# A change to a kernel

A Trainium2 kernel in raw Bass. Each change is traced through the code before it is run; then its result is given, and at the end why.

## The inputs

From the reference program:

~~~python
kernel_name = 'mk_adj_resnorm_d4_adj_r2_c7b944'
~~~

The reference program's inputs, by name, type and shape:

~~~text
x: float32 [4096, 128]
adj: float32 [4096, 4096]
L0_gnn_W_msg: float32 [128, 128]
L0_gnn_b_msg: float32 [128]
L0_gnn_W_ih: float32 [384, 128]
L0_gnn_W_hh: float32 [384, 128]
L0_gnn_b_ih: float32 [384]
L0_gnn_b_hh: float32 [384]
L1_gnn_embed: float32 [128, 128]
L1_gnn_layer: float32 [256, 128]
L1_gnn_embed_bias: float32 [128]
L1_gnn_layer_bias: float32 [128]
L2_gnn_H_v: float32 [128, 1]
L3_gnn_v_node_feats: float32 [4096, 128]
L3_gnn_uv_W1: float32 [128, 128]
L3_gnn_uv_b1: float32 [128]
L3_gnn_uv_W2: float32 [128, 128]
L3_gnn_uv_b2: float32 [128]
L3_gnn_uv_W3: float32 [128, 128]
L3_gnn_uv_b3: float32 [128]
L3_gnn_vu_W1: float32 [128, 128]
L3_gnn_vu_b1: float32 [128]
L3_gnn_vu_W2: float32 [128, 128]
L3_gnn_vu_b2: float32 [128]
L3_gnn_vu_W3: float32 [128, 128]
L3_gnn_vu_b3: float32 [128]
~~~

## The kernel

This version passes the check below. Parts that the changes do not touch are left out, as marked.

~~~python
import concourse.bass as bass
from concourse import mybir
from contextlib import ExitStack
FP32 = mybir.dt.float32
ALU = mybir.AluOpType
ACT = mybir.ActivationFunctionType
AX = mybir.AxisListType
N, F = 4096, 128
P = 128
TILES = N // P
BW = 512
BLOCKS = N // BW
QT = BW // P
CHUNKS = TILES // QT
NEG = -1e9
EPS = 1e-7
MAX_TANH = 1.0 - 1e-6
LN_EPS = 1e-5
SLOPE = 0.01
GRU, HYPER, ATTN, MLP0, ROUNDS = 0, 1, 2, 3, 5
PASSES = MLP0 + ROUNDS
SMALL = {GRU: 6, HYPER: 6, ATTN: 1}
GROUPS, TURN_BUFS = TILES // QT, 4
HALF_ROW = N // 2
LOWEST = -3.0e38
(W_MSG, W_IH, W_HH, W_EMBED, W_TOP, W_BOT, W_UV, W_VU, W_ALL) = (0, 1, 4, 7, 8, 9, 10, 13, 16)
(C_MSG, C_IH, C_HH, C_UV, C_VU, C_ALL) = (0, 1, 4, 7, 9, 11)
R_EMBED, R_LAYER, R_HV, R_UV, R_VU, R_ALL = range(6)
class Steps:
    def __init__(self, engine, sem):
        self.engine, self.sem, self.n = engine, sem, 0
    def count(self, instruction):
        self.n += 1
        instruction.then_inc(self.sem, 1)
    def wait(self):
        self.engine.wait_ge(self.sem, self.n)
    def then(self, instruction):
        self.count(instruction)
        self.wait()
    def restart(self):
        self.engine.sem_clear(self.sem)
        self.n = 0
def small_before(layer, b):
    at = {GRU: 0, HYPER: SMALL[GRU] * BLOCKS, ATTN: (SMALL[GRU] + SMALL[HYPER]) * BLOCKS,
          PASSES - 1: (SMALL[GRU] + SMALL[HYPER] + SMALL[ATTN]) * BLOCKS}[layer]
    return b * SMALL.get(layer, 1) + at
def build(nc, adj, adj_rows, x_nodes, x_feats, weights, columns, rows, out):
    with ExitStack() as ctx:
        def sb(name, *shape):
            return ctx.enter_context(nc.sbuf_tensor(name, [P, *shape], FP32))
        def sem(name):
            return ctx.enter_context(nc.semaphore(name))
        ring = sb("ring", CHUNKS, QT, BW)
        nodes = [sb(f"nodes{i}", TILES, F) for i in range(4)]
        x_in, x_gru, lifted, top_part = nodes
        x_hyper, x_attn = x_gru, lifted
        rounds = [x_attn, x_in, x_gru, x_in, x_gru]
        written = [x_in, x_gru, x_in, x_gru, None]
        xT = sb("xT", N)
        w = sb("w", W_ALL, P)
        cols = sb("cols", C_ALL)
        bias_rz = sb("bias_rz", 2)
        brow = sb("brow", R_ALL, F)
        ident = sb("ident", P)
        ones = sb("ones", P)
        x_sq = sb("x_sq", TILES)
        bias_sq = sb("bias_sq", 2)
        aggT = sb("aggT", BW)
        sqT = sb("sqT", BW)
        t = [sb(f"t{i}", BW) for i in range(6)]
        score_row = xT
        mask = sb("mask", 2, HALF_ROW)
        turned = [sb(f"turned{i}", BW) for i in range(TURN_BUFS)]
        half_max = sb("half_max", 2)
        row_max = sb("row_max", 2, QT)
        minus_max = sb("minus_max", QT)
        half_sum = sb("half_sum", 2, 2, QT)
        stats = sb("stats", QT, 6)
        mv = sb("mv", QT, 2)
# ... lines 80 to 82 left out
        acc = ctx.enter_context(nc.psum_tensor("acc", [P, 2, BW], FP32))
        epi = ctx.enter_context(nc.psum_tensor("epi", [P, 6, BW], FP32))
        e = [epi[:, i, :] for i in range(6)]
        adj_loaded = [sem(f"adj_loaded{c}") for c in range(CHUNKS)]
        adj_used = sem("adj_used")
        params_loaded = sem("params_loaded")
        feats_loaded = sem("feats_loaded")
        consts_ready = sem("consts_ready")
        bias_ready = sem("bias_ready")
        agg_copied = sem("agg_copied")
        mm_done = sem("mm_done")
        act_part = sem("act_part")
        dve_part = sem("dve_part")
# ... lines 96 to 102 left out
        nodes_ready = sem("nodes_ready")
        hidden_lin = sem("hidden_lin")
        score_ready = sem("score_ready")
        masked = sem("masked")
        scaled = sem("scaled")
        logits_ready = sem("logits_ready")
        probs_ready = sem("probs_ready")
        probs_turned = sem("probs_turned")
        turn_copied = sem("turn_copied")
        out_ready, out_stored = sem("out_ready"), sem("out_stored")
        dve_steps, pool_steps = sem("dve_steps"), sem("pool_steps")
        SLOTS = {GRU: 5, HYPER: 2, ATTN: 0}
        def mm_before(p, b):
            per = [SLOTS.get(k, 3) for k in range(PASSES)]
            return b * per[p] + sum(per[:p]) * BLOCKS
        block = ctx.enter_context(nc.Block())
        @block.sync
        def _(sp):
            sp.dma_start(w[:, :, :], weights).then_inc(params_loaded, 16)
            sp.dma_start(cols[:, :], columns).then_inc(params_loaded, 16)
            sp.dma_start(brow[:, :, :].rearrange("p r f -> p (r f)"),
                         rows.to_broadcast([P, R_ALL * F])).then_inc(params_loaded, 16)
            def load(g, b, c, first=False):
                if not first:
                    sp.wait_ge(adj_used, (g - 1) * CHUNKS + c + 1)
                sp.dma_start(ring[:, c, :, :], adj[b, c]).then_inc(adj_loaded[c], 16)
            def load_rows(g, b, c):
                sp.wait_ge(adj_used, (g - 1) * CHUNKS + c + 1)
                sp.dma_start(ring[:, c, :, :].rearrange("p q w -> p (q w)"),
                             adj_rows[b, c // 2, :, c % 2, :]).then_inc(adj_loaded[c], 16)
            sp.dma_start(x_in[:, 0:QT, :], x_nodes[:, 0:QT, :]).then_inc(feats_loaded, 16)
            for c in range(CHUNKS):
                load(0, 0, c, first=True)
                if c == 0:
                    sp.dma_start(x_in[:, QT:, :], x_nodes[:, QT:, :]).then_inc(feats_loaded, 16)
            sp.dma_start(xT[:, :], x_feats).then_inc(feats_loaded, 16)
            for p in range(PASSES):
                with sp.Fori(0 if p else 1, BLOCKS) as b:
                    for c in range(CHUNKS):
                        (load_rows if p == ATTN else load)(b + p * BLOCKS, b, c)
            sp.wait_ge(out_stored, 16 * BLOCKS)
        @block.gpsimd
        def _(pool):
            steps = Steps(pool, pool_steps)
            steps.then(nc.gpsimd.memset(ident[:, :], 0.0))
            nc.gpsimd.affine_select(out=ident[:, :], in_=ident[:, :], compare_op=ALU.not_equal,
                                    fill=1.0, base=0, pattern=[[-1, P]],
                                    channel_multiplier=1).then_inc(consts_ready, 1)
            nc.gpsimd.memset(ones[:, :], 1.0).then_inc(consts_ready, 1)
            def store(b):
                pool.wait_ge(out_ready, b + 1)
                nc.gpsimd.dma_start(out[:, bass.ds(b * QT, QT), :],
                                    top_part[:, bass.ds(b * QT, QT), :]).then_inc(out_stored, 16)
            pool.wait_ge(score_ready, BLOCKS)
            with pool.Fori(0, BLOCKS) as b:
                for k in range(QT):
                    pool.wait_ge(masked, b * QT + (k + 1))
                    half = ring[:, 2 * k + 1, :, :].rearrange("p q w -> p (q w)")
                    nc.gpsimd.tensor_tensor(half, half, score_row[:, HALF_ROW:],
                                            ALU.mult).then_inc(scaled, 1)
            with pool.Fori(0, BLOCKS) as b:
                store(b)
        @block.tensor
        def _(pe):
            def mm(o, lhsT, rhs, start=True, stop=True):
                return nc.tensor.matmul(o, lhsT, rhs, start=start, stop=stop)
            def weight(k):
                return w[:, k, :]
            def gru_msg(b):
                pe.wait_ge(agg_copied, b + 1)
                mm(e[0][:, :], weight(W_MSG), aggT[:, :]).then_inc(mm_done, 1)
            def gru_gates(b):
                pe.wait_ge(act_part, b * 2 + 1)
                feats = xT[:, bass.ds(b * BW, BW)]
                for g in range(2):
                    mm(e[1 + g][:, :], weight(W_IH + g), t[0][:, :], stop=False)
                    mm(e[1 + g][:, :], weight(W_HH + g), feats, start=False)
                mm(e[3][:, :], weight(W_IH + 2), t[0][:, :])
                mm(e[4][:, :], weight(W_HH + 2), feats).then_inc(mm_done, 1)
            def to_nodes(dst, src, done):
                for q in range(QT):
                    last = nc.tensor.transpose(dst[:, q * P:(q + 1) * P],
                                               src[:, q * P:(q + 1) * P], ident[:, :])
                last.then_inc(done, 1)
            def gru_turn(b):
                pe.wait_ge(dve_part, b + 1)
                to_nodes(e[5], t[3], mm_done)
            def gru_turn_back(b):
                pe.wait_ge(ln_out, b + 1)
                to_nodes(e[0], t[4], mm_done)
            def gru_embed(b):
                pe.wait_ge(act_part, b * 2 + 2)
                for k, o in ((W_EMBED, e[1]), (W_TOP, e[2])):
                    for q in range(QT):
                        s = slice(q * P, (q + 1) * P)
                        last = mm(o[:, s], t[5][:, s], weight(k))
                last.then_inc(mm_done, 1)
            def hyper_out(b):
                pe.wait_ge(agg_copied, b + (BLOCKS + 1))
                for q in range(QT):
                    s = slice(q * P, (q + 1) * P)
                    mm(e[0][:, s], aggT[:, s], weight(W_BOT))
                for q in range(QT):
                    last = mm(e[1][:, q:q + 1], sqT[:, q * P:(q + 1) * P], ones[:, 0:1])
                last.then_inc(mm_done, 1)
            def hyper_score(b):
                pe.wait_ge(dve_part, b + (BLOCKS + 1))
                to_nodes(e[2], t[4], mm_done)
            def mlp_slots(r):
                k = (W_UV, W_VU)[r % 2]
                n = r * BLOCKS
                def first(b):
                    pe.wait_ge(agg_copied, b + (MLP0 * BLOCKS + n + 1))
                    mm(e[0][:, :], weight(k), aggT[:, :]).then_inc(mm_done, 1)
                def second(b):
                    pe.wait_ge(dve_part, 2 * b + (2 * BLOCKS + 2 * n + 1))
                    mm(e[1][:, :], weight(k + 1), t[0][:, :]).then_inc(mm_done, 1)
                def third(b):
                    pe.wait_ge(dve_part, 2 * b + (2 * BLOCKS + 2 * n + 2))
                    for q in range(QT):
                        s = slice(q * P, (q + 1) * P)
                        last = mm(e[2][:, s], t[1][:, s], weight(k + 2))
                    last.then_inc(mm_done, 1)
                return {0: first, 2: second, 4: third}
            slots = [{0: gru_msg, 1: gru_gates, 3: gru_turn, 5: gru_turn_back, 6: gru_embed},
                     {0: hyper_out, 6: hyper_score}, {}]
            slots += [mlp_slots(r) for r in range(ROUNDS)]
            def run_slot(p, b, c):
                if c in slots[p]:
                    slots[p][c](b)
            def aggregate(p, value, b, bank, before, first=False):
                g = b + p * BLOCKS
                for c in range(CHUNKS):
                    if p and first:
                        pe.wait_ge(nodes_ready, (p - 1) * BLOCKS + c + 1)
                    pe.wait_ge(adj_loaded[c], g * 16 + 16)
                    for q in range(QT):
                        j = c * QT + q
                        last = mm(acc[:, bank, :], value[:, j, :], ring[:, c, q, :],
                                  start=j == 0, stop=j == TILES - 1)
                    last.then_inc(adj_used, 1)
                    if before:
                        run_slot(*before, c)
            def attend(b, bank):
                def turn(k, g):
                    n = k * GROUPS + g
                    if g % (GROUPS // 2) == 0:
                        pe.wait_ge(probs_ready, b * (2 * QT) + (2 * k + 2 * g // GROUPS + 1))
                    if not (first and n < TURN_BUFS):
                        pe.wait_ge(turn_copied, b * (QT * GROUPS) + (n - TURN_BUFS + 1))
                    row = ring[:, 2 * k:2 * k + 2, :, :].rearrange("p c q w -> p (c q w)")
                    for q in range(QT):
                        j = g * QT + q
                        last = nc.tensor.transpose(e[g % TURN_BUFS][:, q * P:(q + 1) * P],
                                                   row[:, j * P:(j + 1) * P], ident[:, :])
                    last.then_inc(probs_turned, 1)
                def aggregate_group(k, g):
                    n = k * GROUPS + g
                    pe.wait_ge(turn_copied, b * (QT * GROUPS) + (n + 1))
                    for q in range(QT):
                        j = g * QT + q
                        last = mm(acc[:, bank, k * P:(k + 1) * P],
                                  turned[g % TURN_BUFS][:, q * P:(q + 1) * P],
                                  x_hyper[:, j, :], start=j == 0, stop=j == TILES - 1)
                    if g % (GROUPS // 2) == GROUPS // 2 - 1:
                        last.then_inc(adj_used, 1)
                first = isinstance(b, int) and b == 0
                every = [(k, g) for k in range(QT) for g in range(GROUPS)]
                for n, (k, g) in enumerate(every):
                    turn(k, g)
                    if n:
                        aggregate_group(*every[n - 1])
                aggregate_group(*every[-1])
            pe.wait_ge(params_loaded, 48)
            pe.wait_ge(consts_ready, 2)
            pe.wait_ge(feats_loaded, 48)
            for p in range(PASSES):
                value = [x_in, lifted, x_hyper, *rounds][p]
                if p == ATTN:
                    for c in range(CHUNKS):
                        run_slot(HYPER, BLOCKS - 1, c)
                    attend(0, 0)
                    with pe.Fori(0, (BLOCKS - 2) // 2) as i:
                        for k in (1, 2):
                            attend(i * 2 + k, k % 2)
                    attend(BLOCKS - 1, (BLOCKS - 1) % 2)
                    continue
                aggregate(p, value, 0, 0, (p - 1, BLOCKS - 1) if p else None, first=True)
                with pe.Fori(0, (BLOCKS - 2) // 2) as i:
                    for k in (1, 2):
                        aggregate(p, value, i * 2 + k, k % 2, (p, i * 2 + (k - 1)))
                aggregate(p, value, BLOCKS - 1, (BLOCKS - 1) % 2, (p, BLOCKS - 2))
            for c in range(CHUNKS):
                run_slot(PASSES - 1, BLOCKS - 1, c)
        @block.scalar
        def _(act):
            def aggregated(p, b):
                act.wait_ge(adj_used, (b + p * BLOCKS) * CHUNKS + CHUNKS)
            def temps_free(p, b):
                if 0 < p < PASSES - 1:
                    act.wait_ge(nodes_ready, b + p * BLOCKS)
                elif not isinstance(b, int):
                    act.wait_ge(nodes_ready if p == 0 else out_ready, b)
            def small(layer, b, k, func):
                act.wait_ge(small_asked, small_before(layer, b) + k)
                nc.scalar.activation(s_out[:, :], s_in[:, :], func).then_inc(small_done, 1)
            def gru(b):
                aggregated(GRU, b)
                nc.scalar.activation(aggT[:, :], acc[:, b % 2, :], ACT.Copy).then_inc(agg_copied, 1)
                temps_free(GRU, b)
                act.wait_ge(mm_done, mm_before(GRU, b) + 1)
                nc.scalar.activation(t[0][:, :], e[0][:, :], ACT.Relu,
                                     bias=cols[:, C_MSG:C_MSG + 1]).then_inc(act_part, 1)
                act.wait_ge(mm_done, mm_before(GRU, b) + 2)
                for g in range(2):
                    last = nc.scalar.activation(t[1 + g][:, :], e[1 + g][:, :], ACT.Sigmoid,
                                                bias=bias_rz[:, g:g + 1])
                last.then_inc(gate_rz, 1)
                act.wait_ge(gate_lin, b + 1)
                nc.scalar.activation(t[3][:, :], t[1][:, :], ACT.Tanh,
                                     bias=cols[:, C_IH + 2:C_IH + 3]).then_inc(gate_new, 1)
                small(GRU, b, 1, ACT.Sqrt)
                act.wait_ge(ln_out, b + 1)
                nc.scalar.activation(x_gru[:, bass.ds(b * QT, QT), :].rearrange("p q f -> p (q f)"),
                                     t[4][:, :], ACT.Copy)
                act.wait_ge(mm_done, mm_before(GRU, b) + 4)
                nc.scalar.activation(t[5][:, :], e[0][:, :], ACT.Copy).then_inc(act_part, 1)
                act.wait_ge(mm_done, mm_before(GRU, b) + 5)
                nc.scalar.activation(t[0][:, :], e[1][:, :], ACT.Copy).then_inc(w_copied, 1)
                nc.scalar.activation(top_part[:, bass.ds(b * QT, QT), :].rearrange("p q f -> p (q f)"),
                                     e[2][:, :], ACT.Copy).then_inc(top_copied, 1)
                for k, func in enumerate((ACT.Sqrt, ACT.Ln, ACT.Tanh, ACT.Sqrt, ACT.Ln)):
                    small(GRU, b, k + 2, func)
            def hyper(b):
                aggregated(HYPER, b)
                nc.scalar.activation(aggT[:, :], acc[:, b % 2, :], ACT.Copy)
                nc.scalar.activation(sqT[:, :], acc[:, b % 2, :], ACT.Square).then_inc(agg_copied, 1)
                for k, func in enumerate((ACT.Sqrt, ACT.Tanh, ACT.Sqrt, ACT.Ln, ACT.Tanh, ACT.Sqrt)):
                    small(HYPER, b, k + 1, func)
                act.wait_ge(mm_done, mm_before(HYPER, b) + 2)
                nc.scalar.activation(score_row[:, bass.ds(b * BW, BW)], e[2][:, :],
                                     ACT.Copy).then_inc(score_ready, 1)
            def exponentials(b, k, h):
                b, k = (b + 1, 0) if k == QT else (b, k)
                act.wait_ge(logits_ready, b * QT + (k + 1))
                half = ring[:, 2 * k + h, :, :].rearrange("p q w -> p (q w)")
                nc.scalar.activation(half, half, ACT.Exp, bias=minus_max[:, k:k + 1],
                                     accum_out=half_sum[:, b % 2, h, k:k + 1])\
                    .then_inc(probs_ready, 1)
            def attn(b, last=False):
                for k in range(QT):
                    for g in range(GROUPS):
                        act.wait_ge(probs_turned, (b * QT + k) * GROUPS + (g + 1))
                        nc.scalar.activation(turned[g % TURN_BUFS][:, :], e[g % TURN_BUFS][:, :],
                                             ACT.Copy).then_inc(turn_copied, 1)
                        if g in (1, 5) and not (last and k == QT - 1):
                            exponentials(b, k + 1, g // (GROUPS // 2))
                    if k == 1 and not (isinstance(b, int) and b == 0):
                        small(ATTN, b - 1, 1, ACT.Sqrt)
            def mlp(r, b):
                p = MLP0 + r
                aggregated(p, b)
                nc.scalar.activation(aggT[:, :], acc[:, b % 2, :], ACT.Copy).then_inc(agg_copied, 1)
                temps_free(p, b)
                for k in range(2):
                    act.wait_ge(mm_done, mm_before(p, b) + (k + 1))
                    c = (C_UV, C_VU)[r % 2] + k
                    nc.scalar.activation(t[2 + k][:, :], e[k][:, :], ACT.Identity,
                                         bias=cols[:, c:c + 1]).then_inc(hidden_lin, 1)
                if p == PASSES - 1:
                    small(p, b, 1, ACT.Sqrt)
            act.wait_ge(params_loaded, 48)
            act.wait_ge(bias_ready, 1)
            gru(0)
            with act.Fori(1, BLOCKS) as b:
                gru(b)
            with act.Fori(0, BLOCKS) as b:
                hyper(b)
            for h in range(2):
                exponentials(0, 0, h)
            attn(0)
            with act.Fori(1, BLOCKS - 1) as b:
                attn(b)
            attn(BLOCKS - 1, last=True)
            small(ATTN, BLOCKS - 1, 1, ACT.Sqrt)
            for r in range(ROUNDS - 1):
                with act.Fori(0, BLOCKS) as b:
                    mlp(r, b)
            mlp(ROUNDS - 1, 0)
            with act.Fori(1, BLOCKS) as b:
                mlp(ROUNDS - 1, b)
        @block.vector
        def _(dve):
            v = nc.vector
            steps = Steps(dve, dve_steps)
            then = steps.then
            row = [sc[:, k, :] for k in range(24)]
            A, B, C, R, Q = row[:5]
            HALF = slice(0, QT)
            REST = slice(QT, 2 * QT)
            def at(buffer, b):
                return buffer[:, bass.ds(b * QT, QT), :]
            def tiles(x):
                return x[:, :].rearrange("p (q f) -> p q f", q=QT)
            def per_row(x):
                return x.unsqueeze(2).to_broadcast([P, QT, F])
            def per_feature(k):
                return brow[:, k, :].unsqueeze(1).to_broadcast([P, QT, F])
            def tt(o, a, b, op):
                return v.tensor_tensor(o, a, b, op)
            def ts(o, a, s1, s2, op0, op1=None):
                return v.tensor_scalar(o, a, s1, s2, op0, *([op1] if op1 is not None else []))
            def stt(o, a, s, b, op0, op1):
                return v.scalar_tensor_tensor(o, a, s, b, op0, op1)
            def ask(layer, b, k, instruction):
                instruction.then_inc(small_asked, 1)
                dve.wait_ge(small_done, small_before(layer, b) + k)
            def layernorm(y, o, layer, b, k, done):
                for q in range(QT):
                    last = v.bn_stats(stats[:, q, :], y[:, q, :])
                then(last)
                for q in range(QT):
                    last = v.bn_aggr(mv[:, q, :], stats[:, q, :])
                then(last)
                ask(layer, b, k, ts(s_in[:, HALF], mv[:, :, 1], LN_EPS, None, ALU.add))
                then(v.reciprocal(row[5], s_out[:, HALF]))
                for q in range(QT):
                    last = ts(o[:, q, :], y[:, q, :], mv[:, q, 0:1], row[5][:, q:q + 1],
                              ALU.subtract, ALU.mult)
                done(last)
# ... lines 433 to 471 left out
            def moved(y, o, scratch, bias):
                tt(tiles(o), tiles(y), per_row(A), ALU.mult)
                then(tt(tiles(scratch), per_feature(bias), per_row(B), ALU.mult))
                then(tt(o[:, :], o[:, :], scratch[:, :], ALU.add))
            def gru(b):
                feats = xT[:, bass.ds(b * BW, BW)]
                dve.wait_ge(gate_rz, b + 1)
                then(stt(t[1][:, :], e[4][:, :], cols[:, C_HH + 2:C_HH + 3], t[1][:, :],
                         ALU.add, ALU.mult))
                tt(t[1][:, :], t[1][:, :], e[3][:, :], ALU.add).then_inc(gate_lin, 1)
                dve.wait_ge(gate_new, b + 1)
                then(tt(t[1][:, :], feats, t[3][:, :], ALU.subtract))
                then(tt(t[1][:, :], t[1][:, :], t[2][:, :], ALU.mult))
                then(tt(t[1][:, :], t[1][:, :], t[3][:, :], ALU.add))
                tt(t[3][:, :], feats, t[1][:, :], ALU.add).then_inc(dve_part, 1)
                dve.wait_ge(mm_done, mm_before(GRU, b) + 3)
                layernorm(tiles(e[5]), tiles(t[4]), GRU, b, 1, lambda i: i.then_inc(ln_out, 1))
                dve.wait_ge(w_copied, b + 1)
                dve.wait_ge(ln_out, b + 1)
                tt(t[5][:, :], t[4][:, :], t[4][:, :], ALU.mult)
                tt(t[2][:, :], t[0][:, :], t[0][:, :], ALU.mult)
                then(tt(tiles(t[3]), tiles(t[0]), per_feature(R_EMBED), ALU.mult))
                v.tensor_reduce(s_in[:, HALF], tiles(t[5]), AX.X, ALU.add)
                v.tensor_reduce(R, tiles(t[3]), AX.X, ALU.add)
                then(v.tensor_reduce(Q, tiles(t[2]), AX.X, ALU.add))
                v.tensor_copy(x_sq[:, bass.ds(b * QT, QT)], s_in[:, HALF])
                ask(GRU, b, 2, v.tensor_copy(s_in[:, REST], Q))
                norm, root = row[17], row[18]
                ts(norm, s_out[:, HALF], EPS, None, ALU.max)
                then(v.tensor_copy(root, s_out[:, REST]))
                atanh_over(norm, C, GRU, b, 3)
                mobius(t[0], root, 0, GRU, b, 4)
                moved(t[0], t[1], t[2], R_EMBED)
                then(tt(t[2][:, :], t[1][:, :], t[1][:, :], ALU.mult))
                v.tensor_reduce(s_in[:, HALF], tiles(t[2]), AX.X, ALU.add).then_inc(small_asked, 1)
                dve.wait_ge(small_done, small_before(GRU, b) + 5)
                then(ts(norm, s_out[:, HALF], EPS, None, ALU.max))
                atanh_over(norm, C, GRU, b, 6)
                tt(at(lifted, b), tiles(t[1]), per_row(C), ALU.mult).then_inc(nodes_ready, 1)
            def hyper(b):
                dve.wait_ge(mm_done, mm_before(HYPER, b) + 1)
                qa, na, beta, root = row[17], row[18], row[19], row[20]
                v.tensor_copy(qa, e[1][:, 0:QT])
# ... lines 515 to 520 left out
                then(tt(qa, qa, beta, ALU.mult))
                dve.wait_ge(top_copied, b + 1)
                tt(tiles(t[0]), tiles(t[0]), at(top_part, b), ALU.add)
                then(tt(qa, qa, beta, ALU.mult))
# ... lines 525 to 536 left out
                layernorm(tiles(t[1]), tiles(t[2]), HYPER, b, 6, then)
                v.tensor_copy(at(x_hyper, b), tiles(t[2])).then_inc(nodes_ready, 1)
                then(tt(tiles(t[3]), tiles(t[2]), per_feature(R_HV), ALU.mult))
                then(v.tensor_reduce(row[0], tiles(t[3]), AX.X, ALU.add))
                v.tensor_copy(tiles(t[4]), per_row(row[0])).then_inc(dve_part, 1)
            def logits(b, k):
                for h in (1, 0):
                    dve.wait_ge(adj_loaded[2 * k + h], b * 16 + (ATTN * BLOCKS + 1) * 16)
                    half = ring[:, 2 * k + h, :, :].rearrange("p q w -> p (q w)")
                    got = ts(mask[:, h, :], half, 0.0, NEG, ALU.is_equal, ALU.mult)
                    if h:
                        got.then_inc(masked, 1)
                    else:
                        then(got)
                        then(tt(half, half, score_row[:, 0:HALF_ROW], ALU.mult))
                top = row_max[:, b % 2, k:k + 1]
                for h in range(2):
                    half = ring[:, 2 * k + h, :, :].rearrange("p q w -> p (q w)")
                    then(v.tensor_tensor_reduce(
                        out=half, in0=half, in1=mask[:, h, :], scale=1.0, scalar=LOWEST,
                        op0=ALU.add, op1=ALU.max, accum_out=half_max[:, h:h + 1]))
                    if h == 0:
                        dve.wait_ge(scaled, b * QT + (k + 1))
                        then(ts(top, half_max[:, 0:1], 1.0, None, ALU.mult))
                then(ts(top, half_max[:, 1:2], half_max[:, 0:1], None, ALU.max))
                ts(minus_max[:, k:k + 1], row_max[:, b % 2, k:k + 1], -1.0, None,
                   ALU.mult).then_inc(logits_ready, 1)
            def attn_norm(b):
                dve.wait_ge(adj_used, b * CHUNKS + (ATTN * BLOCKS + 1) * CHUNKS)
                total, neighbours = row[17], row[18]
                then(tt(total, half_sum[:, b % 2, 0, :], half_sum[:, b % 2, 1, :], ALU.add))
                ts(neighbours, row_max[:, b % 2, :], NEG, None, ALU.is_gt)
                then(v.reciprocal(total, total))
                then(tt(total, total, neighbours, ALU.mult))
                then(tt(tiles(t[3]), tiles(acc[:, b % 2, :]), per_row(total), ALU.mult))
                tt(tiles(t[3]), tiles(t[3]), at(x_hyper, b), ALU.add).then_inc(agg_copied, 1)
                dve.wait_ge(agg_copied, b + (ATTN * BLOCKS + 1))
                layernorm(tiles(t[3]), at(x_attn, b), ATTN, b, 1,
                          lambda i: i.then_inc(nodes_ready, 1))
            def attn(b, before=None):
                for k in range(QT):
                    logits(b, k)
                    if k == 2 and before is not None:
                        attn_norm(before)
            def leaky(o, x):
                return stt(o, x, SLOPE, x, ALU.mult, ALU.max)
            def mlp(r, b):
                p = MLP0 + r
                for k in range(2):
                    dve.wait_ge(hidden_lin, 2 * b + (2 * r * BLOCKS + k + 1))
                    leaky(t[k][:, :], t[2 + k][:, :]).then_inc(dve_part, 1)
                dve.wait_ge(mm_done, mm_before(p, b) + 3)
                then(tt(tiles(t[4]), tiles(e[2]), per_feature((R_UV, R_VU)[r % 2]), ALU.add))
                if p < PASSES - 1:
                    leaky(at(written[r], b), tiles(t[4])).then_inc(nodes_ready, 1)
                else:
                    then(leaky(t[5][:, :], t[4][:, :]))
                    then(tt(tiles(t[5]), tiles(t[5]), at(x_attn, b), ALU.add))
                    layernorm(tiles(t[5]), at(top_part, b), p, b, 1,
                              lambda i: i.then_inc(out_ready, 1))
            dve.wait_ge(params_loaded, 48)
            v.tensor_tensor(bias_rz[:, :], cols[:, C_IH:C_IH + 2], cols[:, C_HH:C_HH + 2], ALU.add)
            v.memset(s_in[:, :], 1.0)
            for k, r in enumerate((R_EMBED, R_LAYER)):
                then(tt(t[k][:, 0:F], brow[:, r, :], brow[:, r, :], ALU.mult))
                last = v.tensor_reduce(bias_sq[:, k:k + 1], t[k][:, 0:F], AX.X, ALU.add)
            last.then_inc(bias_ready, 1)
            dve.wait_ge(bias_ready, 1)
            dve.wait_ge(feats_loaded, 48)
            with dve.Fori(0, BLOCKS) as b:
                steps.restart()
                gru(b)
            with dve.Fori(0, BLOCKS) as b:
                steps.restart()
                hyper(b)
            dve.wait_ge(score_ready, BLOCKS)
            steps.restart()
            attn(0)
            with dve.Fori(1, BLOCKS) as b:
                steps.restart()
                attn(b, b - 1)
            steps.restart()
            attn_norm(BLOCKS - 1)
            for r in range(ROUNDS):
                with dve.Fori(0, BLOCKS) as b:
                    steps.restart()
                    mlp(r, b)
def kernel(x, adj, L0_gnn_W_msg, L0_gnn_b_msg, L0_gnn_W_ih, L0_gnn_W_hh, L0_gnn_b_ih, L0_gnn_b_hh,
           L1_gnn_embed, L1_gnn_layer, L1_gnn_embed_bias, L1_gnn_layer_bias, L2_gnn_H_v,
           L3_gnn_v_node_feats, L3_gnn_uv_W1, L3_gnn_uv_b1, L3_gnn_uv_W2, L3_gnn_uv_b2,
           L3_gnn_uv_W3, L3_gnn_uv_b3, L3_gnn_vu_W1, L3_gnn_vu_b1, L3_gnn_vu_W2, L3_gnn_vu_b2,
           L3_gnn_vu_W3, L3_gnn_vu_b3):
    import numpy as np
    import concourse.bacc as bacc
    from concourse.bass_utils import run_bass_kernel_spmd
    def a(v):
        return np.asarray(v)
    adj_blocks = a(adj).reshape(BLOCKS, BW, CHUNKS, QT, P).transpose(0, 2, 4, 3, 1)
    adj_rows = a(adj).reshape(BLOCKS, QT, P, 2, HALF_ROW)
    xs = a(x)
    weights = np.concatenate(
        [a(L0_gnn_W_msg).T, a(L0_gnn_W_ih).T, a(L0_gnn_W_hh).T, a(L1_gnn_embed),
         a(L1_gnn_layer)[:F], a(L1_gnn_layer)[F:], a(L3_gnn_uv_W1), a(L3_gnn_uv_W2),
         a(L3_gnn_uv_W3), a(L3_gnn_vu_W1), a(L3_gnn_vu_W2), a(L3_gnn_vu_W3)], axis=1)
    columns = np.stack(
        [a(L0_gnn_b_msg), *a(L0_gnn_b_ih).reshape(3, F), *a(L0_gnn_b_hh).reshape(3, F),
         a(L3_gnn_uv_b1), a(L3_gnn_uv_b2), a(L3_gnn_vu_b1), a(L3_gnn_vu_b2)], axis=1)
    rows = np.concatenate([a(L1_gnn_embed_bias), a(L1_gnn_layer_bias), a(L2_gnn_H_v)[:, 0],
                           a(L3_gnn_uv_b3), a(L3_gnn_vu_b3)])[None, :]
    arrays = {
        "adj": adj_blocks, "adj_rows": adj_rows, "x_nodes": xs.reshape(TILES, P, F).transpose(1, 0, 2),
        "x_feats": xs.T, "weights": weights.reshape(F, W_ALL, P), "columns": columns, "rows": rows,
    }
    arrays = {f"in_{k}": np.ascontiguousarray(v) for k, v in arrays.items()}
    nc = bacc.Bacc("TRN2", target_bir_lowering=False, num_devices=1)
    args = [nc.dram_tensor(k, v.shape, FP32, kind="ExternalInput").ap() for k, v in arrays.items()]
    args.append(nc.dram_tensor("out", (P, TILES, F), FP32, kind="ExternalOutput").ap())
    build(nc, *args)
    r = run_bass_kernel_spmd(nc, [arrays], core_ids=[0])
    return np.ascontiguousarray(np.asarray(r.results[0]["out"]).transpose(1, 0, 2)).reshape(N, F)
~~~

## The check

Each version is built for the chip and then run in the instruction-level simulator with its race detector on. The run must end, and the outputs must be finite and agree with the reference within bounds. A version can fail by a data race, a semaphore race, a deadlock, NaN or inf, wrong values, a read of memory that it has not written, or a refusal by the build. The simulator fills memory that was never written with NaN and refuses most reads of bytes that still belong to an earlier tile.

## Change 1, to the kernel above

~~~diff
--- before.py
+++ after.py
@@ -2,6 +2,7 @@
 from concourse import mybir
 from contextlib import ExitStack
 FP32 = mybir.dt.float32
+FP32R = mybir.dt.float32r
 ALU = mybir.AluOpType
 ACT = mybir.ActivationFunctionType
 AX = mybir.AxisListType
@@ -23,6 +24,8 @@
 GROUPS, TURN_BUFS = TILES // QT, 4
 HALF_ROW = N // 2
 LOWEST = -3.0e38
+HALF_QT, PART_BUFS = QT // 2, 4
+ACT_STAGES, DVE_STAGES = {1: 0, 2: 1, 4: 2, 6: 3}, {2: 0, 4: 1, 6: 2}
 (W_MSG, W_IH, W_HH, W_EMBED, W_TOP, W_BOT, W_UV, W_VU, W_ALL) = (0, 1, 4, 7, 8, 9, 10, 13, 16)
 (C_MSG, C_IH, C_HH, C_UV, C_VU, C_ALL) = (0, 1, 4, 7, 9, 11)
 R_EMBED, R_LAYER, R_HV, R_UV, R_VU, R_ALL = range(6)
@@ -51,12 +54,30 @@
         def sem(name):
             return ctx.enter_context(nc.semaphore(name))
         ring = sb("ring", CHUNKS, QT, BW)
-        nodes = [sb(f"nodes{i}", TILES, F) for i in range(4)]
-        x_in, x_gru, lifted, top_part = nodes
-        x_hyper, x_attn = x_gru, lifted
-        rounds = [x_attn, x_in, x_gru, x_in, x_gru]
-        written = [x_in, x_gru, x_in, x_gru, None]
-        xT = sb("xT", N)
+        def sb_at(name, *shape):
+            tensor = sb(name, *shape)
+            size = 4
+            for n in shape:
+                size *= n
+            return tensor, nc.sbuf_base - size
+        x_in, x_in_at = sb_at("x_in", TILES, F)
+        x_gru, x_gru_at = sb_at("x_gru", TILES, F)
+        x_hyper = x_gru
+        lifted = sb("lifted", TILES, F)
+        x_attn = lifted
+        top_part, top_part_at = sb_at("top_part", TILES, F)
+        xT, xT_at = sb_at("xT", N)
+        work, work_at = sb_at("work", 4, HALF_ROW)
+        def over(name, offset, *shape):
+            return nc.alloc_sbuf_tensor_at(name, [P, *shape], FP32R, offset=offset)
+        split = [(over("value_hi0", x_in_at, TILES, F), over("value_lo0", top_part_at, TILES, F)),
+                 (over("value_hi1", x_gru_at, TILES, F), over("value_lo1", xT_at, TILES, F))]
+        part_size = 4 * HALF_QT * BW
+        adj_hi = [over(f"adj_hi{i}", work_at + i * part_size, HALF_QT, BW)
+                  for i in range(PART_BUFS)]
+        adj_lo = [over(f"adj_lo{i}", work_at + (PART_BUFS + i) * part_size, HALF_QT, BW)
+                  for i in range(PART_BUFS)]
+        result = x_gru
         w = sb("w", W_ALL, P)
         cols = sb("cols", C_ALL)
         bias_rz = sb("bias_rz", 2)
@@ -69,8 +90,8 @@
         sqT = sb("sqT", BW)
         t = [sb(f"t{i}", BW) for i in range(6)]
         score_row = xT
-        mask = sb("mask", 2, HALF_ROW)
-        turned = [sb(f"turned{i}", BW) for i in range(TURN_BUFS)]
+        mask = work[:, 0:2, :]
+        turned = [work[:, 2 + i // QT, (i % QT) * BW:(i % QT + 1) * BW] for i in range(TURN_BUFS)]
         half_max = sb("half_max", 2)
         row_max = sb("row_max", 2, QT)
         minus_max = sb("minus_max", QT)
@@ -86,7 +107,7 @@
         adj_loaded = [sem(f"adj_loaded{c}") for c in range(CHUNKS)]
         adj_used = sem("adj_used")
         params_loaded = sem("params_loaded")
-        feats_loaded = sem("feats_loaded")
+        nodes_loaded, feats_loaded = sem("nodes_loaded"), sem("feats_loaded")
         consts_ready = sem("consts_ready")
         bias_ready = sem("bias_ready")
         agg_copied = sem("agg_copied")
@@ -109,6 +130,8 @@
         probs_ready = sem("probs_ready")
         probs_turned = sem("probs_turned")
         turn_copied = sem("turn_copied")
+        hi_ready = sem("hi_ready")
+        lo_ready = sem("lo_ready")
         out_ready, out_stored = sem("out_ready"), sem("out_stored")
         dve_steps, pool_steps = sem("dve_steps"), sem("pool_steps")
         SLOTS = {GRU: 5, HYPER: 2, ATTN: 0}
@@ -126,20 +149,29 @@
                 if not first:
                     sp.wait_ge(adj_used, (g - 1) * CHUNKS + c + 1)
                 sp.dma_start(ring[:, c, :, :], adj[b, c]).then_inc(adj_loaded[c], 16)
+            def load_again(r, b, c):
+                sp.wait_ge(lo_ready, ((b + r * BLOCKS - 1) * CHUNKS + c + 1) * 2)
+                sp.dma_start(ring[:, c, :, :], adj[b, c]).then_inc(adj_loaded[c], 16)
             def load_rows(g, b, c):
                 sp.wait_ge(adj_used, (g - 1) * CHUNKS + c + 1)
                 sp.dma_start(ring[:, c, :, :].rearrange("p q w -> p (q w)"),
                              adj_rows[b, c // 2, :, c % 2, :]).then_inc(adj_loaded[c], 16)
-            sp.dma_start(x_in[:, 0:QT, :], x_nodes[:, 0:QT, :]).then_inc(feats_loaded, 16)
+            sp.dma_start(x_in[:, 0:QT, :], x_nodes[:, 0:QT, :]).then_inc(nodes_loaded, 16)
             for c in range(CHUNKS):
                 load(0, 0, c, first=True)
                 if c == 0:
-                    sp.dma_start(x_in[:, QT:, :], x_nodes[:, QT:, :]).then_inc(feats_loaded, 16)
+                    sp.dma_start(x_in[:, QT:, :], x_nodes[:, QT:, :]).then_inc(nodes_loaded, 16)
             sp.dma_start(xT[:, :], x_feats).then_inc(feats_loaded, 16)
-            for p in range(PASSES):
+            for p in range(MLP0):
                 with sp.Fori(0 if p else 1, BLOCKS) as b:
                     for c in range(CHUNKS):
                         (load_rows if p == ATTN else load)(b + p * BLOCKS, b, c)
+            for c in range(CHUNKS):
+                load(MLP0 * BLOCKS, 0, c)
+            for r in range(ROUNDS):
+                with sp.Fori(0 if r else 1, BLOCKS) as b:
+                    for c in range(CHUNKS):
+                        load_again(r, b, c)
             sp.wait_ge(out_stored, 16 * BLOCKS)
         @block.gpsimd
         def _(pool):
@@ -152,7 +184,7 @@
             def store(b):
                 pool.wait_ge(out_ready, b + 1)
                 nc.gpsimd.dma_start(out[:, bass.ds(b * QT, QT), :],
-                                    top_part[:, bass.ds(b * QT, QT), :]).then_inc(out_stored, 16)
+                                    result[:, bass.ds(b * QT, QT), :]).then_inc(out_stored, 16)
             pool.wait_ge(score_ready, BLOCKS)
             with pool.Fori(0, BLOCKS) as b:
                 for k in range(QT):
@@ -243,6 +275,26 @@
                     last.then_inc(adj_used, 1)
                     if before:
                         run_slot(*before, c)
+            def aggregate_split(r, b, bank, before, first=False):
+                g = b + (MLP0 + r) * BLOCKS
+                hi, lo = split[r % 2]
+                for c in range(CHUNKS):
+                    if first:
+                        pe.wait_ge(nodes_ready, (MLP0 + r - 1) * BLOCKS + c + 1)
+                    for h in range(2):
+                        pe.wait_ge(lo_ready, ((b + r * BLOCKS) * CHUNKS + c) * 2 + (h + 1))
+                        slot = (2 * c + h) % PART_BUFS
+                        for q in range(HALF_QT):
+                            j = c * QT + h * HALF_QT + q
+                            mm(acc[:, bank, :], hi[:, j, :], adj_hi[slot][:, q, :],
+                               start=j == 0, stop=False)
+                            mm(acc[:, bank, :], hi[:, j, :], adj_lo[slot][:, q, :],
+                               start=False, stop=False)
+                            last = mm(acc[:, bank, :], lo[:, j, :], adj_hi[slot][:, q, :],
+                                      start=False, stop=j == TILES - 1)
+                    last.then_inc(adj_used, 1)
+                    if before:
+                        run_slot(*before, c)
             def attend(b, bank):
                 def turn(k, g):
                     n = k * GROUPS + g
@@ -275,9 +327,9 @@
                 aggregate_group(*every[-1])
             pe.wait_ge(params_loaded, 48)
             pe.wait_ge(consts_ready, 2)
-            pe.wait_ge(feats_loaded, 48)
+            pe.wait_ge(nodes_loaded, 32)
+            pe.wait_ge(feats_loaded, 16)
             for p in range(PASSES):
-                value = [x_in, lifted, x_hyper, *rounds][p]
                 if p == ATTN:
                     for c in range(CHUNKS):
                         run_slot(HYPER, BLOCKS - 1, c)
@@ -287,11 +339,16 @@
                             attend(i * 2 + k, k % 2)
                     attend(BLOCKS - 1, (BLOCKS - 1) % 2)
                     continue
-                aggregate(p, value, 0, 0, (p - 1, BLOCKS - 1) if p else None, first=True)
+                def one(b, bank, before, first=False):
+                    if p < ATTN:
+                        aggregate(p, (x_in, lifted)[p], b, bank, before, first)
+                    else:
+                        aggregate_split(p - MLP0, b, bank, before, first)
+                one(0, 0, (p - 1, BLOCKS - 1) if p else None, first=True)
                 with pe.Fori(0, (BLOCKS - 2) // 2) as i:
                     for k in (1, 2):
-                        aggregate(p, value, i * 2 + k, k % 2, (p, i * 2 + (k - 1)))
-                aggregate(p, value, BLOCKS - 1, (BLOCKS - 1) % 2, (p, BLOCKS - 2))
+                        one(i * 2 + k, k % 2, (p, i * 2 + (k - 1)))
+                one(BLOCKS - 1, (BLOCKS - 1) % 2, (p, BLOCKS - 2))
             for c in range(CHUNKS):
                 run_slot(PASSES - 1, BLOCKS - 1, c)
         @block.scalar
@@ -359,18 +416,31 @@
                             exponentials(b, k + 1, g // (GROUPS // 2))
                     if k == 1 and not (isinstance(b, int) and b == 0):
                         small(ATTN, b - 1, 1, ACT.Sqrt)
-            def mlp(r, b):
+            def mlp(r, b, stage):
                 p = MLP0 + r
-                aggregated(p, b)
-                nc.scalar.activation(aggT[:, :], acc[:, b % 2, :], ACT.Copy).then_inc(agg_copied, 1)
-                temps_free(p, b)
-                for k in range(2):
+                if stage == 0:
+                    aggregated(p, b)
+                    nc.scalar.activation(aggT[:, :], acc[:, b % 2, :],
+                                         ACT.Copy).then_inc(agg_copied, 1)
+                    temps_free(p, b)
+                elif stage < 3:
+                    k = stage - 1
                     act.wait_ge(mm_done, mm_before(p, b) + (k + 1))
                     c = (C_UV, C_VU)[r % 2] + k
                     nc.scalar.activation(t[2 + k][:, :], e[k][:, :], ACT.Identity,
                                          bias=cols[:, c:c + 1]).then_inc(hidden_lin, 1)
-                if p == PASSES - 1:
+                elif p == PASSES - 1:
                     small(p, b, 1, ACT.Sqrt)
+            def round_hi(r, b, before):
+                for c in range(CHUNKS):
+                    act.wait_ge(adj_loaded[c], b * 16 + ((MLP0 + r) * BLOCKS + 1) * 16)
+                    act.wait_ge(adj_used, (b + (MLP0 + r) * BLOCKS) * CHUNKS + (c - 1))
+                    for h in range(2):
+                        part = slice(h * HALF_QT, (h + 1) * HALF_QT)
+                        nc.scalar.activation(adj_hi[(2 * c + h) % PART_BUFS][:, :, :],
+                                             ring[:, c, part, :], ACT.Copy).then_inc(hi_ready, 1)
+                    if c in ACT_STAGES:
+                        before(ACT_STAGES[c])
             act.wait_ge(params_loaded, 48)
             act.wait_ge(bias_ready, 1)
             gru(0)
@@ -384,13 +454,20 @@
             with act.Fori(1, BLOCKS - 1) as b:
                 attn(b)
             attn(BLOCKS - 1, last=True)
-            small(ATTN, BLOCKS - 1, 1, ACT.Sqrt)
-            for r in range(ROUNDS - 1):
-                with act.Fori(0, BLOCKS) as b:
-                    mlp(r, b)
-            mlp(ROUNDS - 1, 0)
-            with act.Fori(1, BLOCKS) as b:
-                mlp(ROUNDS - 1, b)
+            for r in range(ROUNDS):
+                if r == 0:
+                    round_hi(0, 0, lambda n: small(ATTN, BLOCKS - 1, 1, ACT.Sqrt) if n == 0 else None)
+                else:
+                    round_hi(r, 0, lambda n: mlp(r - 1, BLOCKS - 1, n))
+                if r < ROUNDS - 1:
+                    with act.Fori(1, BLOCKS) as b:
+                        round_hi(r, b, lambda n: mlp(r, b - 1, n))
+                else:
+                    round_hi(r, 1, lambda n: mlp(r, 0, n))
+                    with act.Fori(2, BLOCKS) as b:
+                        round_hi(r, b, lambda n: mlp(r, b - 1, n))
+            for stage in range(4):
+                mlp(ROUNDS - 1, BLOCKS - 1, stage)
         @block.vector
         def _(dve):
             v = nc.vector
@@ -561,6 +638,11 @@
                 then(ts(top, half_max[:, 1:2], half_max[:, 0:1], None, ALU.max))
                 ts(minus_max[:, k:k + 1], row_max[:, b % 2, k:k + 1], -1.0, None,
                    ALU.mult).then_inc(logits_ready, 1)
+            def split_value(r, b, x):
+                hi, lo = split[r % 2]
+                then(v.tensor_copy(at(hi, b), tiles(x)))
+                tt(at(lo, b), tiles(x), at(hi, b).bitcast(FP32),
+                   ALU.subtract).then_inc(nodes_ready, 1)
             def attn_norm(b):
                 dve.wait_ge(adj_used, b * CHUNKS + (ATTN * BLOCKS + 1) * CHUNKS)
                 total, neighbours = row[17], row[18]
@@ -571,8 +653,9 @@
                 then(tt(tiles(t[3]), tiles(acc[:, b % 2, :]), per_row(total), ALU.mult))
                 tt(tiles(t[3]), tiles(t[3]), at(x_hyper, b), ALU.add).then_inc(agg_copied, 1)
                 dve.wait_ge(agg_copied, b + (ATTN * BLOCKS + 1))
-                layernorm(tiles(t[3]), at(x_attn, b), ATTN, b, 1,
-                          lambda i: i.then_inc(nodes_ready, 1))
+                layernorm(tiles(t[3]), tiles(t[5]), ATTN, b, 1, then)
+                v.tensor_copy(at(x_attn, b), tiles(t[5]))
+                split_value(0, b, t[5])
             def attn(b, before=None):
                 for k in range(QT):
                     logits(b, k)
@@ -580,20 +663,32 @@
                         attn_norm(before)
             def leaky(o, x):
                 return stt(o, x, SLOPE, x, ALU.mult, ALU.max)
-            def mlp(r, b):
+            def mlp(r, b, stage):
                 p = MLP0 + r
-                for k in range(2):
-                    dve.wait_ge(hidden_lin, 2 * b + (2 * r * BLOCKS + k + 1))
-                    leaky(t[k][:, :], t[2 + k][:, :]).then_inc(dve_part, 1)
+                if stage < 2:
+                    dve.wait_ge(hidden_lin, 2 * b + (2 * r * BLOCKS + stage + 1))
+                    leaky(t[stage][:, :], t[2 + stage][:, :]).then_inc(dve_part, 1)
+                    return
                 dve.wait_ge(mm_done, mm_before(p, b) + 3)
                 then(tt(tiles(t[4]), tiles(e[2]), per_feature((R_UV, R_VU)[r % 2]), ALU.add))
+                then(leaky(t[5][:, :], t[4][:, :]))
                 if p < PASSES - 1:
-                    leaky(at(written[r], b), tiles(t[4])).then_inc(nodes_ready, 1)
+                    split_value(r + 1, b, t[5])
                 else:
-                    then(leaky(t[5][:, :], t[4][:, :]))
                     then(tt(tiles(t[5]), tiles(t[5]), at(x_attn, b), ALU.add))
-                    layernorm(tiles(t[5]), at(top_part, b), p, b, 1,
+                    layernorm(tiles(t[5]), at(result, b), p, b, 1,
                               lambda i: i.then_inc(out_ready, 1))
+            def subtract_hi(r, b, before):
+                for c in range(CHUNKS):
+                    for h in range(2):
+                        n = 2 * c + h
+                        part = slice(h * HALF_QT, (h + 1) * HALF_QT)
+                        dve.wait_ge(hi_ready, (b + r * BLOCKS) * (2 * CHUNKS) + (n + 1))
+                        tt(adj_lo[n % PART_BUFS][:, :, :], ring[:, c, part, :],
+                           adj_hi[n % PART_BUFS][:, :, :].bitcast(FP32),
+                           ALU.subtract).then_inc(lo_ready, 1)
+                    if c in DVE_STAGES:
+                        before(DVE_STAGES[c])
             dve.wait_ge(params_loaded, 48)
             v.tensor_tensor(bias_rz[:, :], cols[:, C_IH:C_IH + 2], cols[:, C_HH:C_HH + 2], ALU.add)
             v.memset(s_in[:, :], 1.0)
@@ -602,7 +697,7 @@
                 last = v.tensor_reduce(bias_sq[:, k:k + 1], t[k][:, 0:F], AX.X, ALU.add)
             last.then_inc(bias_ready, 1)
             dve.wait_ge(bias_ready, 1)
-            dve.wait_ge(feats_loaded, 48)
+            dve.wait_ge(feats_loaded, 16)
             with dve.Fori(0, BLOCKS) as b:
                 steps.restart()
                 gru(b)
@@ -615,12 +710,18 @@
             with dve.Fori(1, BLOCKS) as b:
                 steps.restart()
                 attn(b, b - 1)
+            for r in range(ROUNDS):
+                steps.restart()
+                if r == 0:
+                    subtract_hi(0, 0, lambda n: attn_norm(BLOCKS - 1) if n == 0 else None)
+                else:
+                    subtract_hi(r, 0, lambda n: mlp(r - 1, BLOCKS - 1, n))
+                with dve.Fori(1, BLOCKS) as b:
+                    steps.restart()
+                    subtract_hi(r, b, lambda n: mlp(r, b - 1, n))
             steps.restart()
-            attn_norm(BLOCKS - 1)
-            for r in range(ROUNDS):
-                with dve.Fori(0, BLOCKS) as b:
-                    steps.restart()
-                    mlp(r, b)
+            for stage in range(3):
+                mlp(ROUNDS - 1, BLOCKS - 1, stage)
 def kernel(x, adj, L0_gnn_W_msg, L0_gnn_b_msg, L0_gnn_W_ih, L0_gnn_W_hh, L0_gnn_b_ih, L0_gnn_b_hh,
            L1_gnn_embed, L1_gnn_layer, L1_gnn_embed_bias, L1_gnn_layer_bias, L2_gnn_H_v,
            L3_gnn_v_node_feats, L3_gnn_uv_W1, L3_gnn_uv_b1, L3_gnn_uv_W2, L3_gnn_uv_b2,
~~~

### Trace

1. The diff, in order.
   - Constants: FP32R, HALF_QT = 2, PART_BUFS = 4, and two stage maps: ACT_STAGES {1:0, 2:1, 4:2, 6:3} and DVE_STAGES {2:0, 4:1, 6:2}.
   - Memory: the node buffers are allocated one by one. `work` [4, 2048] replaces `mask` and `turned`. FP32R tensors are laid over x_in, x_gru, top_part, xT and `work`.
   - Semaphores: nodes_loaded is split from feats_loaded, and hi_ready and lo_ready are new.
   - sync: the MLP rounds reload the ring after lo_ready instead of adj_used.
   - gpsimd: the store reads `result`, which is x_gru.
   - tensor: `aggregate_split` issues three matmuls per tile into acc[bank].
   - scalar: `mlp` is cut into stages run inside `round_hi`. The last ATTN `small` moves inside `round_hi(0, 0, ...)`.
   - vector: `split_value` and `subtract_hi` are new. `attn_norm(BLOCKS - 1)` and the `mlp` stages move inside `subtract_hi`.

2. Does SBUF hold it?
   - ring 65536, four node buffers 65536, xT 16384 and work 32768 make 180224.
   - w 8192 gives 188416, and cols and bias_rz add 52. brow 2560, ident and ones 1024, x_sq and bias_sq 136 give 192188.
   - aggT and sqT 4096 and t 12288 give 208572. half_max to mv add 248, for 208820.
   - sc, s_in and s_out are declared in the omitted lines. From their uses they take about 448, for about 209268.
   - The Trainium skill gives about 208 KiB usable (212992 bytes). The sum is below that.

3. Do the overlays fit?
   - part_size = 4·2·512 = 4096 bytes. adj_hi 0..3 take the first 16384 bytes of `work`, which is `mask`. adj_lo 0..3 take the second 16384.
   - `turned[i]` is work[:, 2, i·512 : (i+1)·512], 2048 bytes each. So adj_lo[0] covers turned[0] and turned[1], and adj_lo[1] covers turned[2] and turned[3].
   - Each value overlay is exactly 16384 bytes.

4. Are the value overlays written after their old contents die?
   - hi0 lies over x_in, last read in GRU aggregation. Its first write is `split_value(0, ...)` in ATTN.
   - lo0 lies over top_part, used by `hyper` on the vector engine, which also writes lo0 later, after the `then` that follows that read has waited on a later vector instruction.
   - hi1 and lo1 lie over x_hyper and score_row. They are written in round 0's `mlp`, after ATTN's aggregation (adj_used 192) and after the logits waited on `scaled`.
   - `result` is written in round 4, which reads split[0]. Its last reader was round 3. Closed.

5. Can adj_hi overwrite a live `mask`? Before copying group g = 0 of the last row, the scalar engine has waited, through `exponentials(7, 3)`, for logits_ready 32. That increment follows the last mask read in the vector chain. Closed.

6. Can adj_lo overwrite a live `turned`?
   - For c = 0, `round_hi(0, 0, ...)` waits `adj_used, ... + (c - 1)` = 192 − 1 = 191. ATTN's last group brings 192; 191 is reached at k = 3, g = 3.
   - The scalar engine's last copy waited on the turn with n = 31, issued after the aggregation with n = 29. Matmuls finish in program order, as the Trainium skill's tensor engine page states, so turned[0] and turned[1] are free for adj_lo[0].
   - For adj_lo[1] (c = 0, h = 1), groups 6 and 7 read turned[2] and turned[3], and only 192 covers them. The vector engine waits only on hi_ready 2 there, and adj_loaded[0] rests on adj_used 185. Its own 192 wait, in `attn_norm(7)`, comes after chunk 2. No printed wait orders that write after those reads.
   - Whether the two meet in time depends on the schedule: the scalar engine has two 1024-element copies to finish before the subtraction, while the tensor engine has eight short matmuls left.

7. Does the ring reload hold? `load_again(0, 1, c)` waits lo_ready (c + 1)·2, so both halves of chunk c have been subtracted; each subtraction waited on the scalar copy of the same half. In a middle trip, r = 2, b = 3, c = 4: (3 + 16 − 1)·8 + 5 = 149, doubled to 298. That matches the two increments per chunk. Closed.

8. Do the part buffers recycle safely in steady state? Chunk c uses slots (2c) % 4 and (2c + 1) % 4, last used by chunk c − 2. `adj_used` at base + c − 1 says c − 2 is finished. For c = 0 of block b, base − 1 covers chunk 6 of the previous block. adj_lo is ordered through hi_ready. Closed.

9. Do the interleaved stages on the scalar and vector engines meet at r = 0, b = 0? The scalar order is:
   - c = 0: two copies, hi_ready 2.
   - c = 1: two copies, hi_ready 4. Since 1 is in ACT_STAGES, `before(0)` runs `small(ATTN, BLOCKS - 1, 1, ACT.Sqrt)`.
   - That starts with `act.wait_ge(small_asked, small_before(layer, b) + k)` = 96 + 7 + 1 = 104.
   - Only then c = 2 and hi_ready 5 and 6.

10. The vector order in `subtract_hi(0, 0, ...)` is:
   - c = 0 waits hi_ready 1 and 2; c = 1 waits 3 and 4. Stage 0 is not run there, because DVE_STAGES has 2:0.
   - c = 2, h = 0: n = 4, so `dve.wait_ge(hi_ready, ... + (n + 1))` waits for 5.
   - Only after chunk 2 does `before(0)` call `attn_norm(7)`, whose layernorm `ask` gives the small_asked increment.

11. Can anything else raise small_asked to 104? GRU gives 6·8 = 48, HYPER 48 by SMALL, and ATTN blocks 0 to 6 give 7, in all 103. The next ask after those is `attn_norm(7)`. The `hyper` lines are partly left out, but the counts are those of SMALL, unchanged. Can anything else raise hi_ready to 5? Its only increment is in `round_hi`, behind `small`. So the scalar engine waits for the vector engine's 104, and the vector engine waits for the scalar engine's 5. Neither wait can pass.

12. Does the same cross occur in later rounds? For r ≥ 1, stage 0 on the scalar engine is `aggregated`, which waits on the tensor engine's work for the previous block, and that needs only subtractions already possible. The final round's `small` is stage 3, after c = 6, and the vector engine's stage 2 also follows c = 6, whose copies precede it. The bad offset is confined to the ATTN call, where stage 0 is after c = 1 on one side and after c = 2 on the other.

13. Weighing. The place in step 6 is an unordered write whose overlap is only possible on some schedules, and two long copies stand before it. The cycle of steps 9 to 11 holds on every schedule and stops the run at round 0, block 0, chunk 2. The forecast is a hang there, with the data race as the lesser alternative.

Verdict before the run: it deadlocks (chance of passing: 3 in 100).

### Result

The version failed with a data race.

~~~text
RaceCondition: Single-core race (core 0)
WRITE(adj_lo1_58) without proper synchronization with prior op READ(work) which is PE instruction #2833, but this WRITE is only synchronized with PE instructions through #2832.
Prior Instruction I-2888 :  PE Matmult wait:S[turn_copied]>=255 out=[dt.float32@acc_set+896:[[1024, 128], [1, 128]]] in=[dt.float32@x_gru_set+3072:[[4096, 128], [1, 128]], dt.float32@work_set+5120:[[8192, 128], [1, 128]]] start_tensor_calc=False stop_tensor_calc=False tile_size=(128, 128) tile_position=(0, 0) 
Current Instruction I-8102 : DVE TensorTensor wait:S[hi_ready]>=2 out=[dt.float32r@adj_lo1_58_set:[[1024, 128], [1, 1024]]] in=[dt.float32@ring_set+1024:[[16384, 128], [1, 1024]], dt.float32@adj_hi1_54_set:[[1024, 128], [1, 1024]]] op=AluOpType.subtract  update:S[lo_ready]++1
~~~

## Trying a fix

Step 6 found it: PE #2833 reads work+5120, turned[2], for g = 6; DVE writes adj_lo1 after only hi_ready 2. The moved attn_norm(BLOCKS - 1) holds the needed adj_used 192 wait. Running it first also breaks the deadlock of steps 9 to 11.

~~~diff
--- before.py
+++ after.py
@@ -714,5 +714,6 @@
                 steps.restart()
                 if r == 0:
-                    subtract_hi(0, 0, lambda n: attn_norm(BLOCKS - 1) if n == 0 else None)
+                    attn_norm(BLOCKS - 1)
+                    subtract_hi(0, 0, lambda n: None)
                 else:
                     subtract_hi(r, 0, lambda n: mlp(r - 1, BLOCKS - 1, n))
~~~

The wait for 192 now precedes every adj_lo write, so all turned reads are over. The ask reaches 104 before the vector engine needs hi_ready 1, and the scalar engine reaches its small after chunks 0 and 1 without any lo_ready, so neither waits in a circle. Counts and space are unchanged. The split matmuls have not run yet, so their FP32R operands, accuracy or a hidden race in the rounds are the remaining risk; a pass is more likely. Chance of passing: 83 in 100.

The patched version passed the check.

The pass confirms that the patched version runs clean (it was not run on a chip). The moved call supplies both the missing order and the earlier `small_asked`, so it cures the race; that the hang needed curing was traced, and no run showed it alone. It puts `attn_norm(7)` before the subtractions of chunks 0 to 2 instead of after them, and adj_lo[0] now waits for 192 too, which it did not need. A vector wait for 192 before adj_lo[1] would cure only the race.

## Why change 1 failed

The deciding rule is the check's own: a version fails by a data race, and a write without proper synchronization with an earlier read is one. Before the change `turned` had its own tensors and no subtraction wrote over them.

On a chip the engines run independently and unsynchronized access is a real hazard (Trainium skill, architecture page). Two scalar copies stand in between, so an actual overwrite is possible, not certain (not run).

The trace in hindsight. Step 6 found the exact pair and left it open with "Whether the two meet in time", and step 13 ranked the race below the hang as "only possible on some schedules". The assumption was that a race needs overlap. The check asks whether the write is ordered after the read, and that order is missing on every schedule.

Place settles the rest. The reported write is c = 0, h = 1, while the hang needs the vector engine to reach the wait for hi_ready 5 at c = 2. The race therefore stands earlier on the same queue.

The cycle of steps 9 to 11 recounts correctly, but the race stopped the check before it could show. The patched version does not have it: `attn_norm(BLOCKS - 1)` asks before the first subtraction, and the scalar engine reaches `small` without waiting for one. The other counts recomputed (185, 191, 298) hold, and so does 209268 bytes, given the 448 inferred for the lines left out.

To carry over. When a new buffer is laid over one that another engine still reads, follow every wait that the writer rests on, its own and those reached through other engines, and see whether one of them covers the last read. The count of 191 alone does not decide: adj_lo[0] rested on it too and was safe, because the scalar engine's wait for the last turn covered its readers. Where no chain of waits reaches the read, as for adj_lo[1], the check reports a race whatever the timing, and that write comes before a hang that lies further along the same queue.
